# A change to a kernel

A Trainium2 kernel in Tile for eight cores. Each change is traced through the code before it is run; then its result is given, and at the end why.

## The inputs

From the reference program:

~~~python
kernel_name = 'mk_audio_tower_d1_tok_audfeat768_r4_da238d'
~~~

The reference program's inputs, by name, type and shape, before any split over the cores:

~~~text
x: bfloat16 [64, 256, 192]
L0_tok_W_w: bfloat16 [192, 192]
L0_tok_W_b: bfloat16 [192]
L0_tok_b: bfloat16 [192]
L0_tok_V_w: bfloat16 [1, 192]
L0_tok_V_b: bfloat16 [1]
L0_tok_P_w: bfloat16 [192, 192]
L0_tok_P_b: bfloat16 [192]
L0_attn_basis_w: bfloat16 [64, 192]
L0_attn_core: bfloat16 [64, 64]
L0_attn_head_residual: bfloat16 [12, 64, 64]
L0_attn_value_w: bfloat16 [192, 192]
L0_attn_value_b: bfloat16 [192]
L0_ffn_gate_weight: bfloat16 [8, 192]
L0_ffn_gate_bias: bfloat16 [8]
L0_ffn_w1: bfloat16 [8, 128, 192]
L0_ffn_w2: bfloat16 [8, 192, 128]
L0_ffn_w3: bfloat16 [8, 128, 192]
L0_ffn_sw1: bfloat16 [128, 192]
L0_ffn_sw2: bfloat16 [192, 128]
L0_ffn_sw3: bfloat16 [128, 192]
~~~

## The kernel

This version passes the check below.

~~~python
import concourse.bass as bass
import concourse.tile as tile
from concourse import mybir
from concourse.libnrt import (
    PhysicalAddress,
    get_dma_mask_from_physical,
    logical_to_physical_core_id,
)
F32 = mybir.dt.float32
BF = mybir.dt.bfloat16
FH = mybir.dt.float16
AF = mybir.ActivationFunctionType
OP = mybir.AluOpType
AX = mybir.AxisListType
NB = 8
P = 127
D = 192
NH = 12
E = 9
EPS = 1e-5
def input_shard_spec():
    return {"x": (("core_a", "core_b", "hbm"), None, None)}
def _gather_route(arm):
    me = arm.logical % 8
    dst = logical_to_physical_core_id(arm.logical - me, arm.node_id_4, trn_type="TRN2")
    src = logical_to_physical_core_id(arm.logical, arm.node_id_4, trn_type="TRN2")
    pa = PhysicalAddress.from_phys(dst)
    return me, pa.rid, pa.pnc, get_dma_mask_from_physical(src, dst)
def kernel(tc, ins, outs):
    nc = tc.nc
    out = outs[0][:]
    ins = {k: v[:] for k, v in ins.items()}
    with (
        tc.tile_pool(name="const", bufs=1) as cp,
        tc.tile_pool(name="work", bufs=2) as wp,
        tc.tile_pool(name="small", bufs=3) as sp,
        tc.tile_pool(name="psb", bufs=3, space=bass.MemoryType.PSUM) as pb,
        tc.tile_pool(name="pss", bufs=2, space=bass.MemoryType.PSUM) as ps,
    ):
        _body(tc, nc, ins, out, cp, wp, sp, pb, ps)
def _body(tc, nc, ins, out, cp, wp, sp, pb, ps):
    V, S, G, T, SY = nc.vector, nc.scalar, nc.gpsimd, nc.tensor, nc.sync
    def big(dtype=F32):
        if dtype == BF:
            return pb.tile([128, 2, 1024], BF, name="big", tag="big")
        return pb.tile([128, 2, 512], F32, name="big", tag="big")
    def small(dtype=F32):
        if dtype != F32:
            return ps.tile([128, 1024], dtype, name="sml", tag="sml")
        return ps.tile([128, 512], F32, name="sml", tag="sml")
    x = ins["x"]
    xt = cp.tile([128, NB, 2, D], BF, name="xt")
    xs = cp.tile([128, NB, 2, D], BF, name="xs")
    W1 = cp.tile([128, 320], BF, name="W1")
    W2 = cp.tile([64, 320], BF, name="W2")
    Ww = ins["L0_tok_W_w"]
    for q in range(4):
        b0 = q * 2
        SY.dma_start(out=xt[:, b0:b0 + 2], in_=x[b0:b0 + 2].rearrange("b (j l) f -> j b l f", l=2))
    S.dma_start(out=W1[:, 0:192], in_=Ww[0:128, :])
    S.dma_start(out=W1[:, 192:256], in_=Ww[0:128, 128:192])
    S.dma_start(out=W2[:, 0:192], in_=Ww[128:192, :])
    S.dma_start(out=W2[:, 192:256], in_=Ww[128:192, 128:192])
    bW = cp.tile([128, 2], BF, name="bW")
    bb = cp.tile([128, 2], BF, name="bb")
    for t_, src in ((bW, ins["L0_tok_W_b"]), (bb, ins["L0_tok_b"])):
        G.dma_start(out=t_[:, 0:1], in_=src[0:128].unsqueeze(1))
        for l in range(2):
            G.dma_start(out=t_[64 * l:64 * l + 64, 1:2], in_=src[128:192].unsqueeze(1))
    Vc = cp.tile([128, 3], BF, name="Vc")
    V.memset(Vc[:], 0.0)
    vw = ins["L0_tok_V_w"]
    G.dma_start(out=Vc[:, 0:1], in_=vw[0, 0:128].unsqueeze(1))
    for l in range(2):
        G.dma_start(out=Vc[64 * l:64 * l + 64, 1 + l:2 + l], in_=vw[0, 128:192].unsqueeze(1))
    vb_bc = cp.tile([128, 1], BF, name="vbb")
    G.dma_start(out=vb_bc[:], in_=ins["L0_tok_V_b"].partition_broadcast(128))
    ident = cp.tile([128, 128], BF, name="ident")
    G.memset(ident[:], 0.0)
    G.affine_select(out=ident[:], in_=ident[:], compare_op=OP.not_equal, fill=1.0, base=0,
                    pattern=[[-1, 128]], channel_multiplier=1)
    idh = cp.tile([128, 128], FH, name="idh")
    G.tensor_copy(out=idh[:], in_=ident[:])
    for h in range(2):
        b0 = 4 * h
        SY.dma_start(out=xs[0:P, b0:b0 + 4],
                     in_=x[b0:b0 + 4, 2:256, :].rearrange("b (j l) f -> j b l f", l=2))
    Paug = cp.tile([96, 2, 193], BF, name="Paug")
    SY.dma_start(out=Paug[:, :, 0:192], in_=ins["L0_tok_P_w"].rearrange("(c p) f -> p c f", p=96))
    SY.dma_start(out=Paug[:, :, 192:193], in_=ins["L0_tok_P_b"].rearrange("(c p one) -> p c one", p=96, one=1))
    bas = cp.tile([64, D], BF, name="bas")
    SY.dma_start(out=bas[:], in_=ins["L0_attn_basis_w"][:, :])
    val = cp.tile([96, 2, D], BF, name="val")
    SY.dma_start(out=val[:], in_=ins["L0_attn_value_w"].rearrange("(c p) f -> p c f", p=96))
    core = cp.tile([64, 64], BF, name="core")
    SY.dma_start(out=core[:], in_=ins["L0_attn_core"][:, :])
    hr = cp.tile([64, NH, 64], BF, name="hr")
    SY.dma_start(out=hr[:], in_=ins["L0_attn_head_residual"].rearrange("h r s -> r h s"))
    vbias = cp.tile([128, D], BF, name="vbias")
    SY.dma_start(out=vbias[:], in_=ins["L0_attn_value_b"].partition_broadcast(128))
    gw = cp.tile([8, D], BF, name="gw")
    SY.dma_start(out=gw[:], in_=ins["L0_ffn_gate_weight"][:, :])
    gbias = cp.tile([128, 8], BF, name="gbias")
    SY.dma_start(out=gbias[:], in_=ins["L0_ffn_gate_bias"].partition_broadcast(128))
    w13 = cp.tile([128, E, 2, D], BF, name="w13")
    SY.dma_start(out=w13[:, 0:8, 0, :], in_=ins["L0_ffn_w1"].rearrange("e i d -> i e d"))
    SY.dma_start(out=w13[:, 0:8, 1, :], in_=ins["L0_ffn_w3"].rearrange("e i d -> i e d"))
    SY.dma_start(out=w13[:, 8, 0, :], in_=ins["L0_ffn_sw1"][:, :])
    SY.dma_start(out=w13[:, 8, 1, :], in_=ins["L0_ffn_sw3"][:, :])
    w2n = cp.tile([96, E, 2, 128], BF, name="w2n")
    for c in range(2):
        SY.dma_start(out=w2n[:, 0:8, c, :], in_=ins["L0_ffn_w2"][:, 96 * c:96 * c + 96, :].rearrange("e p i -> p e i"))
        SY.dma_start(out=w2n[:, 8, c, :], in_=ins["L0_ffn_sw2"][96 * c:96 * c + 96, :])
    WA = cp.tile([128, 3, 128], BF, name="WA")
    WB = cp.tile([128, 2, 128], BF, name="WB")
    BD = cp.tile([128, 128], BF, name="BD")
    V.memset(WA[:, 1:3, :], 0.0)
    V.memset(WB[:], 0.0)
    V.memset(BD[:], 0.0)
    biasT = cp.tile([128, 2], F32, name="biasT")
    V.tensor_tensor(out=biasT[:], in0=bW[:], in1=bb[:], op=OP.add)
    pw = small(BF)
    T.transpose(pw[:, 0:128], W1[:, 0:128], ident[:])
    T.transpose(pw[:, 128:192], W2[:, 0:128], ident[0:64, 0:64])
    T.transpose(pw[:, 192:320], W1[:, 128:256], ident[:])
    T.transpose(pw[:, 320:384], W2[:, 128:256], ident[0:64, 0:64])
    V.tensor_copy(out=WA[:, 0, :], in_=pw[:, 0:128])
    V.tensor_copy(out=WA[:, 1, 0:64], in_=pw[:, 128:192])
    V.tensor_copy(out=WA[:, 2, 64:128], in_=pw[:, 128:192])
    for l in range(2):
        r = slice(64 * l, 64 * l + 64)
        V.tensor_copy(out=WB[r, l, :], in_=pw[r, 192:320])
        V.tensor_copy(out=BD[r, 64 * l:64 * l + 64], in_=pw[r, 320:384])
    xT1 = cp.tile([128, 2, 2, 512], BF, name="xT1")
    xT2 = cp.tile([128, 2, 512], BF, name="xT2")
    A1 = cp.tile([128, 2, 2, 512], BF, name="A1")
    A2 = cp.tile([128, 2, 512], BF, name="A2")
    w = cp.tile([128, NB, 4], F32, name="w")
    B = cp.tile([128, NB, 4, P], FH, name="B")
    attT = cp.tile([128, 2, NB * P], FH, name="attT")
    V.memset(attT[96:97, :, :], 1.0)
    def tok_a(h):
        t1 = big(BF)
        for q in range(4):
            for l in range(2):
                T.transpose(t1[:, 0, l * 512 + q * 128:l * 512 + q * 128 + 128], xt[:, 4 * h + q, l, 0:128], ident[:])
        V.tensor_copy(out=xT1[:, h].rearrange("p l n -> p (l n)"), in_=t1[:, 0, :])
        xc = wp.tile([128, 4, 2, 64], BF, name="xc")
        V.tensor_copy(out=xc[:], in_=xt[:, 4 * h:4 * h + 4, :, 128:192])
        for q in range(4):
            T.transpose(t1[:, 1, q * 128:q * 128 + 128], xc[:, q].rearrange("p l f -> p (l f)"), ident[:])
        S.copy(out=xT2[:, h, :], in_=t1[:, 1, 0:512])
    def tok_b(h):
        a = big()
        for l in range(2):
            T.matmul(a[:, l, :], lhsT=WA[:, 0, :], rhs=xT1[:, h, l, :], start=True, stop=False)
            T.matmul(a[:, l, :], lhsT=WB[:, l, :], rhs=xT2[:, h, :], start=False, stop=True)
        S.activation(out=A1[:, h], in_=a[:], func=AF.Tanh, bias=biasT[:, 0:1])
        a2 = small()
        T.matmul(a2[:], lhsT=WA[:, 1, :], rhs=xT1[:, h, 0, :], start=True, stop=False)
        T.matmul(a2[:], lhsT=WA[:, 2, :], rhs=xT1[:, h, 1, :], start=False, stop=False)
        T.matmul(a2[:], lhsT=BD[:], rhs=xT2[:, h, :], start=False, stop=True)
        S.activation(out=A2[:, h], in_=a2[:], func=AF.Tanh, bias=biasT[:, 1:2])
    def tok_c(h):
        sc = small()
        for q in range(4):
            for s in range(2):
                c0 = q * 4 + 2 * s
                n0 = q * 128 + s
                T.matmul(sc[0:P, c0:c0 + 2], lhsT=A2[:, h, n0:n0 + P], rhs=Vc[:, 1:3], start=True, stop=False, skip_group_check=True)
                for l in range(2):
                    T.matmul(sc[0:P, c0 + l:c0 + l + 1], lhsT=A1[:, h, l, n0:n0 + P], rhs=Vc[:, 0:1], start=False, stop=True, skip_group_check=True)
        s4 = sp.tile([128, 4, 4], F32, name="s4")
        V.tensor_scalar(out=s4[0:P].rearrange("p a b -> p (a b)"), in0=sc[0:P, 0:16], scalar1=vb_bc[0:P], scalar2=None, op0=OP.add)
        mx = sp.tile([128, 4], F32, name="mx4")
        V.tensor_reduce(out=mx[0:P], in_=s4[0:P], axis=AX.X, op=OP.max)
        V.tensor_tensor(out=s4[0:P], in0=s4[0:P], in1=mx[0:P].unsqueeze(2).to_broadcast([P, 4, 4]), op=OP.subtract)
        e4 = sp.tile([128, 4, 4], F32, name="e4")
        S.activation(out=e4[0:P], in_=s4[0:P], func=AF.Exp)
        z4 = sp.tile([128, 4], F32, name="z4")
        V.tensor_reduce(out=z4[0:P], in_=e4[0:P], axis=AX.X, op=OP.add)
        r4 = sp.tile([128, 4], F32, name="r4")
        V.reciprocal(out=r4[0:P], in_=z4[0:P])
        V.tensor_tensor(out=w[0:P, 4 * h:4 * h + 4, :], in0=e4[0:P], in1=r4[0:P].unsqueeze(2).to_broadcast([P, 4, 4]), op=OP.mult)
        for q in range(4):
            b = 4 * h + q
            G.affine_select(out=B[0:P, b], in_=w[0:P, b, :].unsqueeze(2).to_broadcast([P, 4, P]),
                            compare_op=OP.is_equal, fill=0.0, base=0, pattern=[[0, 4], [-1, P]], channel_multiplier=1)
    def tok_d(h):
        at = big()
        for q in range(4):
            b = 4 * h + q
            for c in range(2):
                for k in range(4):
                    src = (xt if k < 2 else xs)[0:P, b, k % 2, 96 * c:96 * c + 96]
                    T.matmul(at[0:96, c, q * P:q * P + P], lhsT=src, rhs=B[0:P, b, k, :], start=(k == 0), stop=(k == 3))
        V.tensor_copy(out=attT[0:96, 0, h * 508:h * 508 + 508], in_=at[0:96, 0, 0:508])
        S.copy(out=attT[0:96, 1, h * 508:h * 508 + 508], in_=at[0:96, 1, 0:508])
    R = cp.tile([96, 2, 512], FH, name="R")
    Wall = cp.tile([128, 2, 512], FH, name="Wall")
    Mh = cp.tile([128, NH, 64], BF, name="Mh")
    basc = cp.tile([64, D], FH, name="basc")
    valc = cp.tile([96, 2, D], FH, name="valc")
    def prep_proj():
        G.memset(Mh[64:128], 0.0)
        bm = sp.tile([64, 1], F32, name="bm")
        V.tensor_reduce(out=bm[:], in_=bas[:], axis=AX.X, op=OP.add)
        V.tensor_scalar(out=bm[:], in0=bm[:], scalar1=1.0 / D, scalar2=None, op0=OP.mult)
        V.tensor_scalar(out=basc[:], in0=bas[:], scalar1=bm[:], scalar2=None, op0=OP.subtract)
        vm = sp.tile([96, 2], F32, name="vm")
        V.tensor_reduce(out=vm[:], in_=val[:], axis=AX.X, op=OP.add)
        V.tensor_scalar(out=vm[:], in0=vm[:], scalar1=1.0 / D, scalar2=None, op0=OP.mult)
        for c in range(2):
            V.tensor_scalar(out=valc[:, c, :], in0=val[:, c, :], scalar1=vm[:, c:c + 1], scalar2=None, op0=OP.subtract)
        rp = small(FH)
        for c in range(2):
            o = c * 256
            T.transpose(rp[0:96, o:o + 64], basc[:, 96 * c:96 * c + 96], idh[0:64, 0:64])
            for c2 in range(2):
                T.transpose(rp[0:96, o + 64 + 96 * c2:o + 160 + 96 * c2], valc[:, c2, 96 * c:96 * c + 96], idh[0:96, 0:96])
        G.memset(R[:, :, 0:192], 0.0)
        rv = rp[0:96, 0:512].rearrange("p (c n) -> p c n", c=2)
        V.tensor_copy(out=R[:, :, 192:256], in_=rv[:, :, 0:64])
        V.tensor_copy(out=R[:, :, 256:512], in_=rv[:, :, 0:256])
        for c in range(2):
            G.tensor_copy(out=R[:, c, 96 * c:96 * c + 96], in_=ident[0:96, 0:96])
        wp_ = big()
        for c in range(2):
            m = 96 if c == 0 else 97
            for k in range(2):
                T.matmul(wp_[0:m, c, :], lhsT=Paug[:, k, 96 * c:96 * c + m], rhs=R[:, k, :], start=(k == 0), stop=(k == 1))
        V.tensor_copy(out=Wall[0:96, 0, :], in_=wp_[0:96, 0, :])
        V.tensor_copy(out=Wall[0:97, 1, :], in_=wp_[0:97, 1, :])
        hs = sp.tile([64, 64], F32, name="hs")
        V.tensor_reduce(out=hs[:], in_=hr[:].rearrange("p h s -> p s h"), axis=AX.X, op=OP.add)
        cm = sp.tile([64, 64], F32, name="cm")
        V.tensor_tensor(out=cm[:], in0=core[:], in1=hs[:], op=OP.subtract)
        V.tensor_scalar(out=cm[:], in0=cm[:], scalar1=1.0 / (8 * NH), scalar2=None, op0=OP.mult)
        V.scalar_tensor_tensor(out=Mh[0:64], in0=hr[:], scalar=0.125, in1=cm[:].unsqueeze(1).to_broadcast([64, NH, 64]),
                               op0=OP.mult, op1=OP.add)
    hsb = cp.tile([128, NB, D], F32, name="hsb")
    vaug = cp.tile([128, NB, NH, 17], BF, name="vaug")
    G.memset(vaug[:], 1.0)
    latd = cp.tile([128, NB, 128], BF, name="latd")
    latEO = cp.tile([128, 2, NB * P], BF, name="latEO")
    G.memset(latEO[:], 0.0)
    Qs = cp.tile([128, 6, NB * P], BF, name="Qs")
    mhalf = cp.tile([128, 1], F32, name="mhalf")
    G.memset(mhalf[:], -0.5)
    def rstd_of(st, n):
        mv = sp.tile([128, 2], F32, name="mv")
        V.bn_aggr(out=mv[0:P], in_=st[0:P])
        rs = sp.tile([128, 1], F32, name="rs")
        ve = sp.tile([128, 1], F32, name="ve")
        V.tensor_scalar(out=ve[0:P], in0=mv[0:P, 1:2], scalar1=EPS, scalar2=None, op0=OP.add)
        G.tensor_tensor(out=rs[0:P], in0=ve[0:P], in1=mhalf[0:P], op=OP.pow)
        return mv, rs
    def proj(h):
        for q in range(4):
            b = 4 * h + q
            pj = small()
            T.matmul(pj[0:P, :], lhsT=attT[0:96, 0, b * P:b * P + P], rhs=Wall[0:96, 0, :], start=True, stop=False)
            T.matmul(pj[0:P, :], lhsT=attT[0:97, 1, b * P:b * P + P], rhs=Wall[0:97, 1, :], start=False, stop=True)
            st = sp.tile([128, 6], F32, name="st")
            V.bn_stats(out=st[0:P], in_=pj[0:P, 0:192])
            mv, rs = rstd_of(st, P)
            S.copy(out=hsb[0:P, b, :], in_=pj[0:P, 0:192])
            S.activation(out=latd[0:P, b, :], in_=pj[0:P, 192:320], func=AF.Copy, scale=rs[0:P])
            V.scalar_tensor_tensor(out=vaug[0:P, b, :, 0:16], in0=pj[0:P, 320:512].rearrange("p (h e) -> p h e", h=NH),
                                   scalar=rs[0:P], in1=vbias[0:P].rearrange("p (h e) -> p h e", h=NH), op0=OP.mult, op1=OP.add)
        lt = small(BF)
        for q in range(4):
            T.transpose(lt[:, q * 128:q * 128 + P], latd[0:P, 4 * h + q, :], ident[0:P, 0:P])
        hh = slice(h * 508, h * 508 + 508)
        lv = lt[:, 0:512].rearrange("p (q n) -> p q n", q=4)[:, :, 0:P]
        V.tensor_copy(out=latEO[0:64, 0, hh].rearrange("p (q n) -> p q n", q=4), in_=lv[0:64])
        V.tensor_copy(out=latEO[64:128, 1, hh].rearrange("p (q n) -> p q n", q=4), in_=lv[64:128])
        for pr in range(0, 6, 2):
            qp = big()
            for u in range(2):
                T.matmul(qp[:, u, 0:508], lhsT=Mh[:, 2 * (pr + u):2 * (pr + u) + 2, :], rhs=latEO[:, 0, hh], start=True, stop=True)
            if pr == 2:
                S.copy(out=Qs[:, pr:pr + 2, hh], in_=qp[:, :, 0:508])
            else:
                V.tensor_copy(out=Qs[:, pr:pr + 2, hh], in_=qp[:, :, 0:508])
    h2 = cp.tile([128, NB, D], F32, name="h2")
    xn2 = cp.tile([128, NB, D], FH, name="xn2")
    def attn(b):
        bs = slice(b * P, b * P + P)
        cx = small()
        for g in range(2):
            sT = big()
            for par in range(2):
                T.matmul(sT[0:P, par, 0:381], lhsT=latEO[:, par, bs], rhs=Qs[:, 3 * g:3 * g + 3, bs], start=True, stop=True)
            ex = wp.tile([128, 2, 381], BF, name="ex", bufs=4)
            S.activation(out=ex[0:P], in_=sT[0:P, :, 0:381], func=AF.Exp)
            for u in range(3):
                for par in range(2):
                    hd = 2 * (3 * g + u) + par
                    T.matmul(cx[0:P, hd * 17:hd * 17 + 17], lhsT=ex[0:P, par, u * P:u * P + P], rhs=vaug[0:P, b, hd, :],
                             start=True, stop=True, skip_group_check=True)
        cv = cx[0:P, 0:204].rearrange("p (h e) -> p h e", h=NH)
        rz = sp.tile([128, NH], F32, name="rz")
        V.reciprocal(out=rz[0:P], in_=cv[:, :, 16])
        cn = sp.tile([128, NH, 16], F32, name="cn")
        V.tensor_tensor(out=cn[0:P], in0=cv[:, :, 0:16], in1=rz[0:P].unsqueeze(2).to_broadcast([P, NH, 16]), op=OP.mult)
        G.tensor_tensor(out=h2[0:P, b, :], in0=cn[0:P].rearrange("p h e -> p (h e)"), in1=hsb[0:P, b, :], op=OP.add)
        st = sp.tile([128, 6], F32, name="st")
        V.bn_stats(out=st[0:P], in_=h2[0:P, b, :])
        mv, rs = rstd_of(st, P)
        V.tensor_scalar(out=xn2[0:P, b, :], in0=h2[0:P, b, :], scalar1=mv[0:P, 0:1], scalar2=rs[0:P], op0=OP.subtract, op1=OP.mult)
    w13T = cp.tile([96, E, 2, 2, 128], BF, name="w13T")
    w2T = cp.tile([128, E, D], BF, name="w2T")
    gT = cp.tile([96, 2, 8], BF, name="gT")
    def prep_ffn():
        pg = small(BF)
        for c in range(2):
            T.transpose(pg[0:96, 8 * c:8 * c + 8], gw[:, 96 * c:96 * c + 96], ident[0:8, 0:8])
        V.tensor_copy(out=gT[:], in_=pg[0:96, 0:16].rearrange("p (c e) -> p c e", c=2))
        for e in range(E):
            pt = small(BF)
            for wh in range(2):
                for c in range(2):
                    o = (wh * 2 + c) * 128
                    T.transpose(pt[0:96, o:o + 128], w13[:, e, wh, 96 * c:96 * c + 96], ident[:])
            pt2 = pt[:, 512:704]
            for c in range(2):
                T.transpose(pt2[:, 96 * c:96 * c + 96], w2n[:, e, c, :], ident[0:96, 0:96])
            src = pt[0:96, 0:512].rearrange("p (a n) -> p a n", a=4)
            dst = w13T[:, e].rearrange("p a b n -> p (a b) n")
            if e % 2:
                S.copy(out=dst, in_=src)
                S.copy(out=w2T[:, e, :], in_=pt2)
            else:
                V.tensor_copy(out=dst, in_=src)
                V.tensor_copy(out=w2T[:, e, :], in_=pt2)
    selb = cp.tile([128, 8], F32, name="selb")
    tie = cp.tile([128, 8], F32, name="tie")
    def prep_gate():
        for e in range(8):
            G.memset(tie[:, e:e + 1], -2e-7 * e)
        G.tensor_tensor(out=selb[:], in0=gbias[:], in1=tie[:], op=OP.add)
    cwT_d = nc.dram_tensor("cwT_d", [2, 32, P], BF)
    recv = cp.tile([128, 8, NB, D], BF, name="recv")
    osb = cp.tile([128, NB, D], BF, name="osb")
    cwb = cp.tile([128, 2, 4, 8, P], BF, name="cwb")
    def ffn_norm(h):
        xp = small(FH)
        for c in range(2):
            for q in range(4):
                T.transpose(xp[0:96, c * 512 + q * 128:c * 512 + q * 128 + P], xn2[0:P, 4 * h + q, 96 * c:96 * c + 96], idh[0:P, 0:P])
        xnT = wp.tile([96, 2, 508], FH, name="xnT")
        V.tensor_copy(out=xnT[:].rearrange("p c (q n) -> p c q n", q=4),
                      in_=xp[0:96, :].rearrange("p (c q n) -> p c q n", c=2, q=4)[:, :, :, 0:P])
        lg = small()
        for q in range(4):
            for c in range(2):
                T.matmul(lg[0:P, 8 * q:8 * q + 8], lhsT=xnT[:, c, q * P:q * P + P], rhs=gT[:, c, :], start=(c == 0), stop=(c == 1))
        th = sp.tile([128, 32], F32, name="th")
        S.activation(out=th[0:P], in_=lg[0:P, 0:32], func=AF.Tanh, scale=0.5)
        sg = sp.tile([128, 4, 8], F32, name="sg")
        V.tensor_scalar(out=sg[0:P].rearrange("p a b -> p (a b)"), in0=th[0:P], scalar1=0.5, scalar2=0.5, op0=OP.mult, op1=OP.add)
        sv = sp.tile([128, 4, 8], F32, name="sv")
        V.tensor_tensor(out=sv[0:P], in0=sg[0:P], in1=selb[0:P].unsqueeze(1).to_broadcast([P, 4, 8]), op=OP.add)
        gs = sp.tile([128, 4, 8], F32, name="gs")
        V.memset(gs[0:P, :, 4:8], -1e30)
        svp = sv[0:P].rearrange("p a (g k) -> p a g k", k=2)
        V.tensor_tensor(out=gs[0:P, :, 0:4], in0=svp[:, :, :, 0], in1=svp[:, :, :, 1], op=OP.add)
        m8 = sp.tile([128, 4, 8], F32, name="m8")
        for q in range(4):
            V.max(out=m8[0:P, q, :], in_=gs[0:P, q, :])
        gm = sp.tile([128, 4, 4], F32, name="gm")
        V.tensor_tensor(out=gm[0:P], in0=gs[0:P, :, 0:4], in1=m8[0:P, :, 1:2].to_broadcast([P, 4, 4]), op=OP.is_lt)
        ms = sp.tile([128, 4, 8], F32, name="ms")
        V.scalar_tensor_tensor(out=ms[0:P].rearrange("p a (g k) -> p (a g) k", k=2),
                               in0=gm[0:P].rearrange("p a g -> p (a g)").unsqueeze(2).to_broadcast([P, 16, 2]),
                               scalar=-1e30, in1=sv[0:P].rearrange("p a (g k) -> p (a g) k", k=2), op0=OP.mult, op1=OP.add)
        m9 = sp.tile([128, 4, 8], F32, name="m9")
        for q in range(4):
            V.max(out=m9[0:P, q, :], in_=ms[0:P, q, :])
        sel = sp.tile([128, 4, 8], F32, name="sel")
        V.tensor_tensor(out=sel[0:P], in0=ms[0:P], in1=m9[0:P, :, 1:2].to_broadcast([P, 4, 8]), op=OP.is_ge)
        V.tensor_tensor(out=sel[0:P], in0=sel[0:P], in1=sg[0:P], op=OP.mult)
        sm = sp.tile([128, 4], F32, name="sm")
        V.tensor_reduce(out=sm[0:P], in_=sel[0:P], axis=AX.X, op=OP.add)
        V.tensor_scalar(out=sm[0:P], in0=sm[0:P], scalar1=1e-6, scalar2=None, op0=OP.add)
        rc = sp.tile([128, 4], F32, name="rc")
        V.reciprocal(out=rc[0:P], in_=sm[0:P])
        cw = sp.tile([128, 4, 8], BF, name="cw")
        V.tensor_tensor(out=cw[0:P], in0=sel[0:P], in1=rc[0:P].unsqueeze(2).to_broadcast([P, 4, 8]), op=OP.mult)
        ct = small(BF)
        T.transpose(ct[0:32, 0:P], cw[0:P].rearrange("p a b -> p (a b)"), ident[0:P, 0:P])
        cs = sp.tile([32, P], BF, name="cs")
        V.tensor_copy(out=cs[:], in_=ct[0:32, 0:P])
        SY.dma_start(out=cwT_d[h], in_=cs[:])
        SY.dma_start(out=cwb[:, h].rearrange("p a e n -> p (a e n)"),
                     in_=cwT_d[h].rearrange("a n -> (a n)").partition_broadcast(128))
        return xnT
    def ffn(h, xnT):
        gg = wp.tile([128, E, 508], BF, name="gg")
        for e in [8, 0, 1, 2, 3, 4, 5, 6, 7]:
            hp = big()
            for wh in range(2):
                for c in range(2):
                    T.matmul(hp[:, wh, 0:508], lhsT=w13T[:, e, wh, c, :], rhs=xnT[:, c, :], start=(c == 0), stop=(c == 1))
            sl = wp.tile([128, 508], BF, name="sl", bufs=3)
            S.activation(out=sl[:], in_=hp[:, 0, 0:508], func=AF.Silu)
            V.tensor_tensor(out=gg[:, e, :], in0=hp[:, 1, 0:508], in1=sl[:], op=OP.mult)
            if e < 8:
                V.tensor_tensor(out=gg[:, e, :].rearrange("p (a n) -> p a n", a=4), in0=gg[:, e, :].rearrange("p (a n) -> p a n", a=4),
                                in1=cwb[:, h, :, e, :], op=OP.mult)
        for q2 in range(2):
            y = small()
            for u in range(2):
                q = 2 * q2 + u
                for i, e in enumerate([8, 0, 1, 2, 3, 4, 5, 6, 7]):
                    T.matmul(y[0:P, u * D:u * D + D], lhsT=gg[:, e, q * P:q * P + P], rhs=w2T[:, e, :], start=(i == 0), stop=(i == 8))
            b0 = 4 * h + 2 * q2
            V.tensor_tensor(out=osb[0:P, b0:b0 + 2].rearrange("p a d -> p (a d)"), in0=y[0:P, 0:2 * D],
                            in1=h2[0:P, b0:b0 + 2].rearrange("p a d -> p (a d)"), op=OP.add)
    ov = out.rearrange("(r b) p d -> r p b d", b=NB)
    def send(cc, hlf):
        hb = slice(4 * hlf, 4 * hlf + 4)
        for arm in tc.SwitchCoreId([mybir.EngineType.Pool], n=256):
            me, rid, pnc, mask = _gather_route(arm)
            if me == 0:
                n = 0
                for r in range(1, 8):
                    src = logical_to_physical_core_id(arm.logical + r, arm.node_id_4, trn_type="TRN2")
                    n += bin(get_dma_mask_from_physical(src, int(arm) % 128)).count("1")
                cc.wait_entry_barrier(synchronizes=[recv[:]])
                cc.wait_inc(cc.sems[hlf], n, acquire=[recv[:]])
            else:
                cc.remote_dma(recv[0:P, me, hb, :], osb[0:P, hb, :], remote_sem=cc.sems[hlf],
                              pid=pnc, routing_id=rid, dma_engine_mask=mask)
        SY.dma_start(out=ov[0, :, hb], in_=osb[0:P, hb])
        for r in range(1, 8):
            SY.dma_start(out=ov[r, :, hb], in_=recv[0:P, r, hb])
    tok_a(0)
    tok_b(0)
    tok_a(1)
    tok_b(1)
    tok_c(0)
    prep_proj()
    tok_c(1)
    tok_d(0)
    tok_d(1)
    proj(0)
    prep_gate()
    V.memset(recv[:], 0.0)
    proj(1)
    with tc.collective(replica_groups=[list(range(8))], shared_outs=[recv[:]], sems=2) as cc:
        for b in range(4):
            attn(b)
        prep_ffn()
        xn_0 = ffn_norm(0)
        for b in range(4, 8):
            attn(b)
        ffn(0, xn_0)
        send(cc, 0)
        xn_1 = ffn_norm(1)
        ffn(1, xn_1)
        send(cc, 1)
~~~

## The check

Each version is built for the chip and then run in the instruction-level simulator with its race detector on. The run must end, and the outputs must be finite and agree with the reference within bounds. A version can fail by a data race, a semaphore race, a deadlock, NaN or inf, wrong values, a read of memory that it has not written, or a refusal by the build. The simulator fills memory that was never written with NaN and refuses most reads of bytes that still belong to an earlier tile. Tile gives a tile its slot at its first write; tiles of one tag take their slots in the order in which the code first writes them, while other ready work may be reordered; a deadlock over slots is found when the kernel is built.

## Change 1, to the kernel above

~~~diff
--- before.py
+++ after.py
@@ -54,33 +54,33 @@
     W1 = cp.tile([128, 320], BF, name="W1")
     W2 = cp.tile([64, 320], BF, name="W2")
     Ww = ins["L0_tok_W_w"]
-    for q in range(4):
-        b0 = q * 2
-        SY.dma_start(out=xt[:, b0:b0 + 2], in_=x[b0:b0 + 2].rearrange("b (j l) f -> j b l f", l=2))
-    S.dma_start(out=W1[:, 0:192], in_=Ww[0:128, :])
-    S.dma_start(out=W1[:, 192:256], in_=Ww[0:128, 128:192])
-    S.dma_start(out=W2[:, 0:192], in_=Ww[128:192, :])
-    S.dma_start(out=W2[:, 192:256], in_=Ww[128:192, 128:192])
-    bW = cp.tile([128, 2], BF, name="bW")
-    bb = cp.tile([128, 2], BF, name="bb")
-    for t_, src in ((bW, ins["L0_tok_W_b"]), (bb, ins["L0_tok_b"])):
-        G.dma_start(out=t_[:, 0:1], in_=src[0:128].unsqueeze(1))
-        for l in range(2):
-            G.dma_start(out=t_[64 * l:64 * l + 64, 1:2], in_=src[128:192].unsqueeze(1))
-    Vc = cp.tile([128, 3], BF, name="Vc")
-    V.memset(Vc[:], 0.0)
-    vw = ins["L0_tok_V_w"]
-    G.dma_start(out=Vc[:, 0:1], in_=vw[0, 0:128].unsqueeze(1))
-    for l in range(2):
-        G.dma_start(out=Vc[64 * l:64 * l + 64, 1 + l:2 + l], in_=vw[0, 128:192].unsqueeze(1))
-    vb_bc = cp.tile([128, 1], BF, name="vbb")
-    G.dma_start(out=vb_bc[:], in_=ins["L0_tok_V_b"].partition_broadcast(128))
     ident = cp.tile([128, 128], BF, name="ident")
     G.memset(ident[:], 0.0)
     G.affine_select(out=ident[:], in_=ident[:], compare_op=OP.not_equal, fill=1.0, base=0,
                     pattern=[[-1, 128]], channel_multiplier=1)
     idh = cp.tile([128, 128], FH, name="idh")
     G.tensor_copy(out=idh[:], in_=ident[:])
+    S.dma_start(out=W1[:, 0:192], in_=Ww[0:128, :])
+    S.dma_start(out=W2[:, 0:192], in_=Ww[128:192, :])
+    for q in range(4):
+        b0 = q * 2
+        SY.dma_start(out=xt[:, b0:b0 + 2], in_=x[b0:b0 + 2].rearrange("b (j l) f -> j b l f", l=2))
+    G.tensor_copy(out=W1[:, 192:256], in_=W1[:, 128:192])
+    G.tensor_copy(out=W2[:, 192:256], in_=W2[:, 128:192])
+    vec = cp.tile([128, 2, 3], BF, name="vec")
+    srcs = (ins["L0_tok_W_b"], ins["L0_tok_b"], ins["L0_tok_V_w"][0])
+    for k in range(3):
+        S.dma_start(out=vec[:, 0, k:k + 1], in_=srcs[k][0:128].unsqueeze(1))
+    for k in range(3):
+        for l in range(2):
+            G.dma_start(out=vec[64 * l:64 * l + 64, 1, k:k + 1], in_=srcs[k][128:192].unsqueeze(1))
+    Vc = cp.tile([128, 3], BF, name="Vc")
+    V.memset(Vc[:], 0.0)
+    V.tensor_copy(out=Vc[:, 0:1], in_=vec[:, 0, 2:3])
+    for l in range(2):
+        V.tensor_copy(out=Vc[64 * l:64 * l + 64, 1 + l:2 + l], in_=vec[64 * l:64 * l + 64, 1, 2:3])
+    vb_bc = cp.tile([128, 1], BF, name="vbb")
+    G.dma_start(out=vb_bc[:], in_=ins["L0_tok_V_b"].partition_broadcast(128))
     for h in range(2):
         b0 = 4 * h
         SY.dma_start(out=xs[0:P, b0:b0 + 4],
@@ -118,7 +118,7 @@
     V.memset(WB[:], 0.0)
     V.memset(BD[:], 0.0)
     biasT = cp.tile([128, 2], F32, name="biasT")
-    V.tensor_tensor(out=biasT[:], in0=bW[:], in1=bb[:], op=OP.add)
+    V.tensor_tensor(out=biasT[:], in0=vec[:, :, 0], in1=vec[:, :, 1], op=OP.add)
     pw = small(BF)
     T.transpose(pw[:, 0:128], W1[:, 0:128], ident[:])
     T.transpose(pw[:, 128:192], W2[:, 0:128], ident[0:64, 0:64])
@@ -138,7 +138,7 @@
     w = cp.tile([128, NB, 4], F32, name="w")
     B = cp.tile([128, NB, 4, P], FH, name="B")
     attT = cp.tile([128, 2, NB * P], FH, name="attT")
-    V.memset(attT[96:97, :, :], 1.0)
+    G.memset(attT[96:97, 1, :], 1.0)
     def tok_a(h):
         t1 = big(BF)
         for q in range(4):
@@ -341,7 +341,7 @@
             G.memset(tie[:, e:e + 1], -2e-7 * e)
         G.tensor_tensor(out=selb[:], in0=gbias[:], in1=tie[:], op=OP.add)
     cwT_d = nc.dram_tensor("cwT_d", [2, 32, P], BF)
-    recv = cp.tile([128, 8, NB, D], BF, name="recv")
+    stage = nc.dram_tensor("stage", [8, NB, P, D], BF)[:]
     osb = cp.tile([128, NB, D], BF, name="osb")
     cwb = cp.tile([128, 2, 4, 8, P], BF, name="cwb")
     def ffn_norm(h):
@@ -419,8 +419,8 @@
             V.tensor_tensor(out=osb[0:P, b0:b0 + 2].rearrange("p a d -> p (a d)"), in0=y[0:P, 0:2 * D],
                             in1=h2[0:P, b0:b0 + 2].rearrange("p a d -> p (a d)"), op=OP.add)
     ov = out.rearrange("(r b) p d -> r p b d", b=NB)
-    def send(cc, hlf):
-        hb = slice(4 * hlf, 4 * hlf + 4)
+    def send(cc, k, b0, n_b):
+        hb = slice(b0, b0 + n_b)
         for arm in tc.SwitchCoreId([mybir.EngineType.Pool], n=256):
             me, rid, pnc, mask = _gather_route(arm)
             if me == 0:
@@ -428,14 +428,16 @@
                 for r in range(1, 8):
                     src = logical_to_physical_core_id(arm.logical + r, arm.node_id_4, trn_type="TRN2")
                     n += bin(get_dma_mask_from_physical(src, int(arm) % 128)).count("1")
-                cc.wait_entry_barrier(synchronizes=[recv[:]])
-                cc.wait_inc(cc.sems[hlf], n, acquire=[recv[:]])
+                cc.wait_entry_barrier(synchronizes=[stage])
+                cc.wait_inc(cc.sems[k], n, acquire=[stage])
+                of = out.rearrange("(r b) p d -> r b (p d)", b=NB)
+                sf = stage.rearrange("r b p d -> r b (p d)")
+                G.dma_start(out=of[1:8, hb].rearrange("r b n -> r (b n)").rearrange("r (u n) -> r u n", u=16),
+                            in_=sf[1:8, hb].rearrange("r b n -> r (b n)").rearrange("r (u n) -> r u n", u=16))
             else:
-                cc.remote_dma(recv[0:P, me, hb, :], osb[0:P, hb, :], remote_sem=cc.sems[hlf],
+                cc.remote_dma(stage[me, hb].rearrange("b p d -> p b d"), osb[0:P, hb, :], remote_sem=cc.sems[k],
                               pid=pnc, routing_id=rid, dma_engine_mask=mask)
         SY.dma_start(out=ov[0, :, hb], in_=osb[0:P, hb])
-        for r in range(1, 8):
-            SY.dma_start(out=ov[r, :, hb], in_=recv[0:P, r, hb])
     tok_a(0)
     tok_b(0)
     tok_a(1)
@@ -447,17 +449,16 @@
     tok_d(1)
     proj(0)
     prep_gate()
-    V.memset(recv[:], 0.0)
     proj(1)
-    with tc.collective(replica_groups=[list(range(8))], shared_outs=[recv[:]], sems=2) as cc:
+    with tc.collective(replica_groups=[list(range(8))], shared_outs=[stage], sems=4) as cc:
         for b in range(4):
             attn(b)
         prep_ffn()
         xn_0 = ffn_norm(0)
         for b in range(4, 8):
             attn(b)
+        xn_1 = ffn_norm(1)
         ffn(0, xn_0)
-        send(cc, 0)
-        xn_1 = ffn_norm(1)
+        send(cc, 0, 0, 4)
         ffn(1, xn_1)
-        send(cc, 1)
+        send(cc, 1, 4, 4)
~~~

### Trace

1. Hunks in order.
 - Start-up: `ident`/`idh` move earlier; `W1`/`W2` columns 192:256 now come from Pool copies; `bW`, `bb` and the `Vc` loads give way to `vec` [128,2,3] plus Vector copies.
 - `biasT` reads `vec[:, :, 0]` and `vec[:, :, 1]`.
 - The ones row of `attT` shrinks to plane 1 and moves to Pool.
 - `recv` (SBUF) becomes `stage`, a DRAM tensor [8,8,127,192].
 - `send` takes (k, b0, n_b); the core-0 arm gains a Pool DRAM-to-DRAM DMA; seven SY stores per half disappear.
 - The memset of `recv` goes; `shared_outs=[stage]`, `sems=4`.
 - `ffn_norm(1)` runs before `ffn(0)`.

2. Are `W1` and `W2` complete before the transposes? `W1[:, 128:256]` needs columns 128:192 from `S.dma_start(out=W1[:, 0:192]...)` and 192:256 from `G.tensor_copy(out=W1[:, 192:256], in_=W1[:, 128:192])`. The old second load fetched `Ww[0:128, 128:192]`, which is the content of columns 128:192 of `W1`. The copy depends on the DMA through the tile, and source and destination are disjoint. `W2` is the same on 64 partitions. Columns 256:320 are read by nobody. Both operands are SBUF, so Pool may touch them.

3. Are all parts of `vec` written? For k=0,1,2, `vec[:, 0, k]` takes 128 elements; for l=0 partitions 0..63 and for l=1 partitions 64..127 of `vec[:, 1, k]` take elements 128..191. That covers 128 x 2 x 3. `ins["L0_tok_V_w"][0]` is one row of 192, since the old code read `vw[0, 0:128]`. The 1-D slices then `unsqueeze(1)` to [128,1] and [64,1]. `biasT` adds element 0 to element 1 at a step of 3: column 0 is features 0..127, column 1 the doubled tail, equal to the old `bW + bb`.

4. `Vc`: memset, then column 0 from `vec[:, 0, 2:3]`. For l=0, `Vc[0:64, 1:2]`; for l=1, `Vc[64:128, 2:3]`, each from the same partitions of `vec`. Starts 0 and 64 are equal on both sides, and the offsets are multiples of two bytes, which is the element alignment that the Trainium skill asks for (SBUF page). Three writes overlap the memset on Vector, and Tile tracks them on one tile. The values match the old ones.

5. Does anything read plane 0 of row 96 of `attT`, now unwritten? In `proj`, `lhsT=attT[0:96, 0, ...]` stops at partition 95, and `lhsT=attT[0:97, 1, ...]` includes 96. The Pool memset covers all 1016 columns of plane 1. `tok_d` writes only partitions 0..95, so nothing overwrites the ones.

6. Shapes of the new remote write. For me=3, half 1: `stage[3, 4:8].rearrange("b p d -> p b d")` is [127,4,192], and `osb[0:P, 4:8, :]` is [127,4,192]. Both are BF. Core 0 waits on `cc.sems[k]` for n, the sum of mask bits over r=1..7, as the increments per sender are counted; `k` is 0 then 1, inside the four allocated. Each semaphore is used for one half only, so half-1 arrivals cannot satisfy the half-0 wait. Two semaphores stay idle; no printed line waits on them.

7. The gather copy. `of[1:8, hb]` is [7,4,24384]; the b step is 127*192 = 24384, equal to the row length, so `r b n -> r (b n)` merges to 97536, and /16 = 6096 gives [7,16,6096]. `sf` has the same strides, with r step 8*24384. Flat order on both sides is b, p, d, so element (r,b,p,d) lands on output row 8r+b. Runs are 12192 bytes. The old stores from `recv` were on SY, which cannot cast, so `out` is BF as `stage` is. The slowest dimension is 7, which limits the engines used, a matter of speed only.

8. Can the copy read before the data land? It stands after `cc.wait_inc(cc.sems[k], n, acquire=[stage])` and reads `stage`, the acquired tensor, in the same arm. Half 0 reads rows 1..7, b 0..3; the only writes which may still be arriving are half 1, b 4..7. Disjoint bytes. Row 0 of `stage` is never written and `sf[1:8]` never reads it.

9. What goes with the removed memset and stores? The memset kept non-root cores from storing unwritten `recv` bytes. Those stores now exist only in the arm with me == 0, so no core reads an unwritten `stage`. On cores 1..7 output rows 8..63 now stay unwritten. Formerly these held zeros there, which could not agree with the full result either, and each such core held its own shard as row block 0. The passing version therefore implies that core 0's output is the compared one. A finiteness test of other cores' outputs is not visible in the printed lines.

10. Concurrent writes to `out` on core 0: SY writes `ov[0, :, hb]`, Pool writes blocks 1..7. They are disjoint for both halves. `osb` is only read by the remote DMA and the SY store; half 1 of `ffn` writes `osb` b 4..7 while half 0 is read.

11. Does moving `ffn_norm(1)` exhaust slots? `xnT` uses `wp` with two buffers: `xn_0` and `xn_1` are both live, two slots, no third is requested. `cwb[:, h]` and `cwT_d[h]` are indexed by half. `xp`, `lg` and `ct` share `sml` in two slots, each evacuated by Vector or Scalar without needing a later `sml` tile; `cx` of `attn(7)` is released by its own normalisation. `xn2` for q 4..7 is written by `attn(4)`..`attn(7)`, before the call. `gg` is requested twice with two slots. `big` is unaffected.

12. Could Pool block on core 0? `send(cc, 0, 0, 4)` waits there for seven peers. After it only `send(cc, 1, 4, 4)` has Pool work; `ffn_norm` and `ffn` contain no `G` instruction. Peers do not wait on core 0 between halves in any printed line. No cycle is seen. SBUF falls by 8*8*192*2 = 24576 bytes per partition, while `vec` adds a handful.

13. Weighing: no certain fault was found. The riskiest new access is the Pool DMA that reads `stage`; `cc.wait_inc(cc.sems[k], n, acquire=[stage])` closes it. The remaining doubts are whether the collective layer takes a DRAM shared output, on which the Trainium skill says only that a remote DMA into HBM exists, and a build refusal of the DMA inside the arm. Unwritten rows on other cores come after those. The forecast is that the version passes.

Verdict before the run: it passes the check (chance of passing: 77 in 100).

### Result

The version passed the check.

## Why change 1 passed

A near version produced NaN or inf:

~~~text
concourse.bass_interp.WorkerFailure: Worker process crashed during simulation: 3 (exit code 1)
Worker 3 raised bass_rust.NonfiniteError: stage has 682752 nan elements, 100%
~~~

From that version to this one:

~~~diff
--- before.py
+++ after.py
@@ -431,12 +431,12 @@
                 cc.wait_entry_barrier(synchronizes=[stage])
                 cc.wait_inc(cc.sems[k], n, acquire=[stage])
+                of = out.rearrange("(r b) p d -> r b (p d)", b=NB)
+                sf = stage.rearrange("r b p d -> r b (p d)")
+                G.dma_start(out=of[1:8, hb].rearrange("r b n -> r (b n)").rearrange("r (u n) -> r u n", u=16),
+                            in_=sf[1:8, hb].rearrange("r b n -> r (b n)").rearrange("r (u n) -> r u n", u=16))
             else:
                 cc.remote_dma(stage[me, hb].rearrange("b p d -> p b d"), osb[0:P, hb, :], remote_sem=cc.sems[k],
                               pid=pnc, routing_id=rid, dma_engine_mask=mask)
         SY.dma_start(out=ov[0, :, hb], in_=osb[0:P, hb])
-        of = out.rearrange("(r b) p d -> r b (p d)", b=NB)
-        sf = stage.rearrange("r b p d -> r b (p d)")
-        SY.dma_start(out=of[1:8, hb].rearrange("r b n -> r (b n)").rearrange("r (u n) -> r u n", u=16),
-                     in_=sf[1:8, hb].rearrange("r b n -> r (b n)").rearrange("r (u n) -> r u n", u=16))
     tok_a(0)
     tok_b(0)
~~~

The easiest place to break was the move from `recv` to the DRAM tensor `stage`. `recv` was cleared on every core by `V.memset(recv[:], 0.0)`; that line is gone and nothing replaces it. Cores with `me` from 1 to 7 push into core 0's copy, so their own `stage` is never written. What keeps this right is the placement of the `G.dma_start` that reads `sf[1:8, hb]`: it stands in the `if me == 0` arm, so only the core that receives the pushes reads them.

In the near version the same copy was an `SY.dma_start` after the arms, on every core. Worker 3 reports "stage has 682752 nan elements, 100%", and 7 x 4 x 127 x 192 = 682752 is exactly one half's read of `sf[1:8, hb]`. The rule comes from the code and the message: memory never written is NaN, and a core may read only those bytes of its own `stage` that something has written.

On core 0, order comes from `acquire=[stage]`. `cc.wait_inc` by default executes nothing; it makes the later read of `stage` in that arm wait for that arm's count `n`. Rows 1 to 7 of the half have landed by then, and row 0 is not read.

The trace in hindsight. The forecast was right. Step 9 decided it: it saw that the removed memset had protected non-root cores and that the reads of the shared buffer now exist only under `me == 0`. Step 8 supplied the other half, the `acquire=[stage]` line. 

The pass settles three doubts in the simulator: a DRAM shared output is accepted, the DMA inside the arm builds, and output rows 8 to 63 left unwritten on cores 1 to 7 do not fail the check. Step 9's view that core 0's output is the one compared was an inference about a check whose code is not printed. A chip run is not run.

To carry over. When a buffer filled by remote writes loses its clearing memset, check on every core which reads of it remain: a read after the arms runs also on cores that receive nothing, while one in the receiving arm, after its `acquire=`, does not.
